# A change to a kernel

A Trainium2 kernel in raw Bass. Each change is traced through the code before it is run; then its result is given, and at the end why.

## The inputs

From the reference program:

~~~python
kernel_name = 'mk_adj_ffn_d2_adj_r2_1c24be'
~~~

The reference program's inputs, by name, type and shape:

~~~text
x: float32 [4096, 128]
adj: float32 [4096, 4096]
L0_gnn_W_in1: float32 [128, 256]
L0_gnn_b_in1: float32 [256]
L0_gnn_W_out1: float32 [256, 256]
L0_gnn_b_out1: float32 [256]
L0_gnn_W_self1: float32 [128, 256]
L0_gnn_b_self1: float32 [256]
L0_gnn_g1: float32 [256]
L0_gnn_be1: float32 [256]
L0_gnn_W_in2: float32 [256, 128]
L0_gnn_b_in2: float32 [128]
L0_gnn_W_out2: float32 [128, 128]
L0_gnn_b_out2: float32 [128]
L0_gnn_W_self2: float32 [256, 128]
L0_gnn_b_self2: float32 [128]
L0_gnn_g2: float32 [128]
L0_gnn_be2: float32 [128]
L0_ffn_gate_w: float32 [128, 8]
L0_ffn_gate_b: float32 [8]
L0_ffn_w1: float32 [8, 128, 512]
L0_ffn_b1: float32 [8, 512]
L0_ffn_w2: float32 [8, 512, 128]
L0_ffn_b2: float32 [8, 128]
L1_gnn_W: float32 [128]
L1_ffn_route_id: int32 [64]
L1_ffn_Wi: float32 [256, 128]
L1_ffn_bi: float32 [256]
L1_ffn_Wr: float32 [2, 16, 256, 256]
L1_ffn_br: float32 [2, 16, 256]
L1_ffn_Ws: float32 [2, 1, 256, 256]
L1_ffn_bs: float32 [2, 1, 256]
L1_ffn_Wo: float32 [128, 256]
L1_ffn_bo: float32 [128]
~~~

## The kernel

This version passes the check below. Parts that the changes do not touch are left out, as marked.

~~~python
from contextlib import ExitStack
import concourse.bass as bass
from concourse import mybir
F32 = mybir.dt.float32
BF16 = mybir.dt.bfloat16
I8 = mybir.dt.int8
I32 = mybir.dt.int32
U32 = mybir.dt.uint32
ALU = mybir.AluOpType
ACT = mybir.ActivationFunctionType
AX = mybir.AxisListType
ds = bass.ds
# ... lines 13 to 15 left out
DH = 256
NT = N // P
# ... lines 18 to 20 left out
HT = NT // 2
HALF = HT * BW
# ... lines 23 to 31 left out
CHUNKS = ((0, 1), (1, 3), (3, 6), (6, 10), (10, 14), (14, 18), (18, 24), (24, 32))
FIRST = 1
# ... lines 34 to 40 left out
SB = BW // SEG
KH = DH // P
L2 = 2
SH = SB // 2
# ... lines 45 to 59 left out
def build(nc, A, out):
    ctx = ExitStack()
    with ctx:
# ... lines 63 to 180 left out
        SLICE = 4
        NS = L2 * E2 // SLICE
        def slice_of(i):
            l, c = i // (NS // L2), i % (NS // L2)
            return ring[0][l][:, c * SLICE * KH * DH:(c + 1) * SLICE * KH * DH].rearrange("p (e n) -> p e n", e=SLICE, n=KH * DH)
        STORED = ((), (), (0,), (1,), (2, 3), (4,), (5, 6), (7,))
        HC = D // 2
        NQ = NT // 2
        QP = NQ // 4
        SW = BW // 2
        tf = [ring[0][0][:, NQ * HC * i:NQ * HC * (i + 1)] for i in range(4)]
        T1, T2, T3, T4n = [v.rearrange("p (q c) -> p q c", q=NQ, c=HC) for v in tf]
        def form_buffer(v):
            return v.rearrange("p (q c) -> p q c", q=QP, c=SW)
        at = 4 * NQ * HC
# ... lines 196 to 207 left out
        rows_of = S.rearrange("p (q j d c) -> p q j d c", q=NQ, j=2, d=2, c=HC)
        B11, B12, B21, B22 = rows_of[:, :, 0, 0, :], rows_of[:, :, 0, 1, :], rows_of[:, :, 1, 0, :], rows_of[:, :, 1, 1, :]
# ... lines 210 to 339 left out
        s_yin = [sem(f"s_yin{c}") for c in range(len(CHUNKS))]
# ... lines 341 to 344 left out
        s_hid2 = sem("s_hid2")
        s_quart3 = sem("s_quart3")
        s_agg3 = sem("s_agg3")
        s_tform = sem("s_tform")
# ... lines 349 to 365 left out
        s_wkept = sem("s_wkept")
# ... lines 367 to 392 left out
        def cols_of(k):
            return slice(blk(k) * BW, (blk(k) + 1) * BW)
        ticks = {nc.sync: sem("tick_sp"), nc.scalar: sem("tick_act"), nc.gpsimd: sem("tick_pool"), nc.vector: sem("tick_dve")}
        def alone(eng):
            eng.sem_inc(ticks[eng], 1)
# ... lines 398 to 408 left out
        def _(sp):
# ... lines 410 to 465 left out
            def refill2(j, slot):
                for n, q in enumerate(ORDER2):
# ... lines 468 to 481 left out
            for n, q in enumerate(ORDER2):
# ... lines 483 to 495 left out
            for n, q in enumerate(ORDER2):
# ... lines 497 to 514 left out
            for e in range(2, E1):
# ... lines 516 to 522 left out
                for i in STORED[e]:
                    sp.wait_ge(s_pre, i + 1)
                    alone(sp)
                    sp.dma_start(w_d[SLICE * i:SLICE * (i + 1)].rearrange("e p n -> p e n"), slice_of(i)).then_inc(s_wkept, 16)
            for par in range(2):
                sp.wait_ge(s_sc2[par], 16 * CT * E1 // 2)
            for c, (lo, hi) in enumerate(CHUNKS):
# ... lines 530 to 548 left out
            sp.wait_ge(s_wkept, 16 * NS)
# ... lines 550 to 575 left out
        def _(act):
# ... lines 577 to 623 left out
            def step2(k, slot, rnd, prev, nxt):
# ... lines 625 to 629 left out
                if k in BY_ROWS:
                    for t in range(BT):
                        act.wait_ge(s_gate_part, (k - 1) * BT + t + 1)
                        alone(act)
                        for i in range(E1 // 2):
                            some = gate_part[t % 2][:, i * D:(i + 1) * D]
                            at = t * E1 + i
                            last = nc.scalar.activation(some, some, ACT.Copy, accum_out=lg[:, at:at + 1])
# ... lines 638 to 651 left out
            def expert(e, par):
# ... lines 653 to 656 left out
                if e == E1 - 1:
                    for n, (lo, hi) in enumerate(LPARTS):
# ... lines 659 to 673 left out
            for c, (lo, hi) in enumerate(CHUNKS):
                if c >= FIRST:
# ... lines 676 to 680 left out
                    last.then_inc(s_hid2, 1)
# ... lines 682 to 763 left out
        def _(pool):
# ... lines 765 to 783 left out
            for c, (lo, hi) in enumerate(XPARTS):
# ... lines 785 to 840 left out
            for i in range(E1 // 2):
                for par in range(2):
                    for n, (lo, hi) in enumerate(parts_of(2 * i + par)):
# ... lines 844 to 849 left out
            for c, (lo, hi) in enumerate(CHUNKS):
# ... lines 851 to 853 left out
                if c < FIRST:
                    power.then_inc(s_rstd3, 1)
                else:
                    power.then_inc(s_pow3, 1)
                    pool.wait_ge(s_pow3, c - FIRST + 1)
# ... lines 859 to 874 left out
            for h in range(2):
                some = slice(h * H2, (h + 1) * H2)
                inv_sqrt(H2, mv8[:, some, 1], s_mv4, NB + h, s_rstd4, first_power + NB + h, ve[:, some], rstd[:, some])
# ... lines 878 to 880 left out
        def _(dve):
# ... lines 882 to 895 left out
            def normalise_x(c):
                dve.wait_ge(s_rstd0, c + 1)
                alone(dve)
                for t in range(*XPARTS[c]):
                    tile = S[:, t * D:t * D + LAST]
                    last = nc.vector.tensor_scalar(tile, tile, mv0[:, 2 * t:2 * t + 1], rstd0[:, t:t + 1], ALU.subtract, ALU.mult)
# ... lines 902 to 918 left out
            def mask_block(slot, th, tmp):
                for h in range(2):
                    with dve.Fori(0, HT) as t:
# ... lines 922 to 956 left out
            def masked_products(k):
# ... lines 958 to 964 left out
                with dve.Fori(0, D) as d:
                    nc.vector.memset(fix_acc, 0.0)
                    dve.drain()
                    for h in range(2):
                        with dve.Fori(0, HT) as t:
                            nc.vector.scalar_tensor_tensor(fix_acc, ring[slot_of(k)][h][:, ds(t * BW, BW)],
                                                           S[:, ds(t * D + d + h * HT * D, 1)], fix_acc, ALU.mult, ALU.add)
# ... lines 972 to 991 left out
            def scales(k):
                slot = k % 2
                tb = slice(blk(k) * BT, (blk(k) + 1) * BT)
# ... lines 995 to 1009 left out
            def self_rows(k):
                for u in range(2):
                    dve.wait_ge(s_self, k * 2 + u + 1)
                    alone(dve)
                    some = slice(u * 2 * DH, (u + 1) * 2 * DH)
                    nc.vector.tensor_copy(z1[:, some], O[u][:, :]).then_inc(s_zpre, 1)
# ... lines 1016 to 1029 left out
            def layer2_inputs(k):
                dve.drain()
                for u in range(2):
# ... lines 1033 to 1035 left out
                    cols = slice(blk(k) * BW + u * 2 * D, blk(k) * BW + (u + 1) * 2 * D)
# ... lines 1037 to 1047 left out
            def column_sums(k):
                last32 = slice(P - 32, P)
# ... lines 1050 to 1061 left out
            def fold_weights():
                dve.wait_ge(s_wts, 16 * len(WEIGHTS))
                alone(dve)
                for kk in range(KH):
                    nc.vector.tensor_scalar(t_in1d[:, kk * P:(kk + 1) * P], t_in1T[:, kk * P:(kk + 1) * P],
                                            t_in1T[:, kk * P + LAST:kk * P + LAST + 1], None, ALU.subtract)
# ... lines 1068 to 1118 left out
            def normed_rows(x1, tiles_of):
                for t in tiles_of:
                    nc.vector.tensor_scalar(rows[:, t * ROW:t * ROW + D], x1[t], mv8[:, t, 0:1], rstd[:, t:t + 1], ALU.subtract, ALU.mult)
            def add_branch(k):
# ... lines 1123 to 1127 left out
                for t in range(BT):
                    c = slice(t * D, (t + 1) * D)
# ... lines 1130 to 1134 left out
                for t in range(BT):
                    nc.vector.scalar_tensor_tensor(ot[t], ot[t], mv8[:, t, 0:1], g2, ALU.subtract, ALU.mult)
# ... lines 1137 to 1146 left out
            def gate_products(k, x1, t):
                half = E1 // 2
                x1_t = x1[t].unsqueeze(1).to_broadcast([P, half, D])
# ... lines 1150 to 1155 left out
                nc.vector.tensor_tensor(tiles(gate_part[t % 2], half), x1_t, tiles(gate_rows[:, 0:half * D], half), ALU.mult).then_inc(s_gate_part, 1)
                nc.vector.tensor_tensor(tiles(gate_part[2], half), x1_t, tiles(gate_rows[:, half * D:E1 * D], half), ALU.mult)
                dve.drain()
                nc.vector.tensor_reduce(lg[:, t * E1 + half:(t + 1) * E1], tiles(gate_part[2], half), AX.X, ALU.add)
                dve.drain()
            def route(k):
# ... lines 1162 to 1185 left out
                nc.vector.tensor_tensor(shift, gbc, shift, ALU.subtract)
# ... lines 1187 to 1204 left out
                nc.vector.tensor_tensor(e3(lg), e3(lg), bce(lmax), ALU.subtract).then_inc(s_l2, 1)
# ... lines 1206 to 1323 left out
            def add_self(i):
                l = i // (NS // L2)
# ... lines 1326 to 1334 left out
            for e in range(E1):
                expert(e, e % 2, e // 2 if e >= 2 else None)
                if e + 2 < E1:
                    tags(e + 2, e % 2)
                if e + 4 < NS:
                    add_self(e + 4)
            dve.wait_ge(s_wts3, 16 * len(F2_INPUTS))
            for l in range(L2):
                for kk in range(KH):
                    lm = l * KH + kk
                    nc.vector.tensor_scalar(b_r[:, lm * E2:(lm + 1) * E2], b_r[:, lm * E2:(lm + 1) * E2], b_s[:, lm:lm + 1], None, ALU.add)
            dve.drain().then_inc(s_fin2, 1)
            def add_y(c):
                cols = slice(CHUNKS[c][0] * D, CHUNKS[c][1] * D)
                dve.wait_ge(s_yin[c], 16)
                nc.vector.tensor_tensor(R[:, cols], R[:, cols], S[:, cols], ALU.add)
            def moments_y(c):
                lo, hi = CHUNKS[c]
                add_y(c)
                dve.drain()
                for t in range(lo, hi):
                    nc.vector.bn_stats(st6[:, 6 * (t - lo):6 * (t - lo) + 6], R[:, t * D:(t + 1) * D])
                dve.drain()
                for t in range(lo, hi):
                    last = nc.vector.bn_aggr(mv3[:, 2 * t:2 * t + 2], st6[:, 6 * (t - lo):6 * (t - lo) + 6])
                dve.drain()
                last = nc.vector.tensor_scalar(ve3[:, lo:hi], tiles(mv3, NT, 2)[:, lo:hi, 1], LN_EPS, None, ALU.add)
                if c >= FIRST:
                    last = nc.vector.tensor_scalar(nm3[:, lo:hi], tiles(mv3, NT, 2)[:, lo:hi, 0], -1.0, None, ALU.mult)
                last.then_inc(s_mv3, 1)
                dve.drain()
            moments_y(0)
            for c in range(1, len(CHUNKS)):
                moments_y(c)
                if c == FIRST:
                    for first in range(FIRST):
                        dve.wait_ge(s_rstd3, first + 1)
                        alone(dve)
                        for t in range(*CHUNKS[first]):
                            tc = slice(t * D, (t + 1) * D)
                            last = nc.vector.tensor_scalar(S[:, tc], R[:, tc], mv3[:, 2 * t:2 * t + 1], rstd3[:, t:t + 1], ALU.subtract, ALU.mult)
                        last.then_inc(s_hid, 1)
            def raw_rows(k, g):
                dve.wait_ge(s_wu, (k - 1) * (L2 * SB) + (g + 1) * SH)
                alone(dve)
                if g >= 2:
                    dve.wait_ge(s_rt, (k - 1) * NG + g - 1)
                    alone(dve)
                nc.vector.tensor_copy(raw[g % 2], LB[g][:, :]).then_inc(s_rc, 1)
            def relu_rows(k, g):
                l, s = g * SH // SB, g * SH % SB
                dve.wait_ge(s_rt, (k - 1) * NG + g + 1)
                alone(dve)
                for m in range(KH):
                    src = (T, PA)[g % 2][m][:, 0:SH * SEG]
                    bias = b_last[:, l * KH + m, s:s + SH].unsqueeze(2).to_broadcast([P, SH, SEG])
                    add = nc.vector.tensor_tensor(tiles(group_rows(g, m), SH, SEG), tiles(src, SH, SEG), bias, ALU.add)
                    if m == 0:
                        add.then_inc(s_la, 1)
                dve.drain()
                rows = group_rows(g, KH - 1)
                nc.vector.tensor_scalar(rows, rows, 0.0, None, ALU.max).then_inc(s_lv, 1)
            def last_hn3():
                x3 = x3_of(NB)
                for h in range(2):
                    at = slice(h * HW, (h + 1) * HW)
                    dve.wait_ge(s_oTt, NB + 1 + h)
                    alone(dve)
                    nc.vector.tensor_tensor(x3[:, at], O[h][:, at], R[:, ds((NB - 1) * BW + h * HW, HW)], ALU.add)
                    dve.drain()
                    stats(lambda t: x3[:, t * D:(t + 1) * D], (h + 1) * H2, h * H2).then_inc(s_mv4, 1)
                for h in range(2):
                    dve.wait_ge(s_rstd4, NB + h)
                    alone(dve)
                    for t in range(h * H2, (h + 1) * H2):
                        c = slice(t * D, (t + 1) * D)
                        last = nc.vector.tensor_scalar(hn3[:, c], x3[:, c], mv8[:, t, 0:1], rstd[:, t:t + 1], ALU.subtract, ALU.mult)
                    last.then_inc(s_hn3, 1)
                out_rows3(NB - 1)
                dve.wait_ge(s_bl, 1)
                alone(dve)
                for l in range(L2):
                    for g in (2 * l, 2 * l + 1):
# ... lines 1418 to 1434 stand in the diff
                dve.wait_ge(s_ring[1][qq], b * 16 + 128)
                alone(dve)
                if c >= 2:
                    dve.wait_ge(s_quart3, 3 + c - 1)
                    alone(dve)
                nc.vector.tensor_tensor(S1[c % 2], q21, q22, ALU.add).then_inc(s_form, 1)
            def cross_forms(b, qq):
                q11, q12, q21, q22 = parts(qq)
                nc.vector.tensor_tensor(q21, q11, q21, ALU.subtract).then_inc(s_form, 1)
                dve.drain()
            def second_forms(b, qq):
                c = (b - 1) * 4 + qq
                q11, q12, q21, q22 = parts(qq)
                nc.vector.tensor_tensor(S2[c % 2], S1[c % 2], q11, ALU.subtract).then_inc(s_form, 1)
                dve.drain()
            def third_forms(b, qq):
                c = (b - 1) * 4 + qq
                q11, q12, q21, q22 = parts(qq)
                nc.vector.tensor_tensor(S4[c % 2], q12, S2[c % 2], ALU.subtract).then_inc(s_form, 1)
            def add_cross(b):
                dve.wait_ge(s_e, b)
                alone(dve)
                nc.vector.tensor_tensor(Fh, PA[0][:, SW:BW], Eh, ALU.add)
                dve.drain()
                nc.vector.tensor_tensor(Eh[HC:P, :], Eh[HC:P, :], Ex[HC:P, :], ALU.add).then_inc(s_f, 1)
                dve.drain()
            def both_halves(b):
                dve.wait_ge(s_fx, b)
                alone(dve)
                nc.vector.tensor_tensor(Fh, Fh, Fx, ALU.add)
                dve.drain()
                nc.vector.tensor_scalar(Fh, Fh, w_g[:, 0:1], None, ALU.mult)
                dve.drain()
            def add_outer(b):
                dve.wait_ge(s_quart3, quarters_done(b, 3))
                alone(dve)
                nc.vector.scalar_tensor_tensor(Eh[HC:P, :], PA[1][HC:P, SW:BW], w_g[HC:P, 0:1], Eh[HC:P, :], ALU.mult, ALU.add)
                dve.wait_ge(s_oTt, b + 1)
                alone(dve)
                if b < NB - 1:
                    nc.vector.scalar_tensor_tensor(oT[:, SW:BW], PA[1][:, SW:BW], w_g[:, 0:1], Fh, ALU.mult, ALU.add)
                    dve.drain()
                    nc.vector.scalar_tensor_tensor(oT[:, 0:SW], PA[1][:, 0:SW], w_g[:, 0:1], Eh, ALU.mult, ALU.add).then_inc(s_oT, 1)
                else:
                    dve.drain()
                    for half, some in ((Eh, slice(0, SW)), (Fh, slice(SW, BW))):
                        nc.vector.scalar_tensor_tensor(oT[:, some], PA[1][:, some], w_g[:, 0:1], half, ALU.mult, ALU.add).then_inc(s_oT, 1)
            def aggregate_rows(k):
                x3 = x3_of(k)
                dve.wait_ge(s_oTt, k + 1)
                alone(dve)
                nc.vector.tensor_tensor(x3, SM[:, :], R[:, ds((k - 1) * BW, BW)], ALU.add).then_inc(s_x3, 1)
                dve.drain()
                stats(lambda t: x3[:, t * D:(t + 1) * D], BT).then_inc(s_mv4, 1)
            def normed(k):
                x3 = x3_of(k)
                dve.wait_ge(s_rstd4, k)
                alone(dve)
                for t in range(BT):
                    c = slice(t * D, (t + 1) * D)
                    last = nc.vector.tensor_scalar(hn3[:, c], x3[:, c], mv8[:, t, 0:1], rstd[:, t:t + 1], ALU.subtract, ALU.mult)
                last.then_inc(s_hn3, 1)
            def out_rows3(k):
                dve.wait_ge(s_x3b, k)
                alone(dve)
                if k > 1:
                    dve.wait_ge(s_stored, (k - 1) * 16)
                    alone(dve)
                dve.wait_ge(s_fin, k)
                alone(dve)
                nc.vector.tensor_tensor(ob, (PA[0] if k == NB - 1 else SR)[:, :], x3_of(k), ALU.add).then_inc(s_out, 1)
                dve.drain()
            def second_layer_rows(k):
                raw_rows(k, 2)
                raw_rows(k, 3)
            def first_layer_rows(k):
                raw_rows(k, 0)
                raw_rows(k, 1)
            def split_step(k):
                if k > 1:
                    add_outer(k - 1)
                    third_forms(k, 0)
                sum_forms(k, 1)
                cross_forms(k, 1)
                second_forms(k, 1)
                third_forms(k, 1)
                aggregate_rows(k)
                sum_forms(k, 2)
                cross_forms(k, 2)
                normed(k)
                if k == NB - 1:
                    second_layer_rows(k - 1)
                second_forms(k, 2)
                third_forms(k, 2)
                sum_forms(k, 3)
                if 1 < k < NB - 1:
                    second_layer_rows(k - 1)
                cross_forms(k, 3)
                second_forms(k, 3)
                third_forms(k, 3)
                if k < NB - 1:
                    sum_forms(k + 1, 0)
                    if k > 1:
                        out_rows3(k - 1)
                    cross_forms(k + 1, 0)
                    add_cross(k)
                    raw_rows(k, 0)
                    second_forms(k + 1, 0)
                    raw_rows(k, 1)
                    both_halves(k)
                else:
                    first_layer_rows(k)
                    out_rows3(k - 1)
# ... lines 1548 to 1558 stand in the diff
            last_hn3()
            dve.wait_ge(s_x3b, NB)
            alone(dve)
            dve.wait_ge(s_stored, (NB - 1) * 16)
            alone(dve)
            for h in range(2):
                at = slice(h * BW // 2, (h + 1) * BW // 2)
                dve.wait_ge(s_fin, NB + h)
                alone(dve)
                nc.vector.tensor_tensor(ob[:, at], T[h][:, at], x3_of(NB)[:, at], ALU.add).then_inc(s_out, 1)
            dve.drain()
        @block.tensor
        def _(pe):
            def weight_products():
                pe.wait_ge(s_wprep, 1)
                pe.wait_ge(s_const, 2)
                nc.tensor.matmul(SR[:, 0:DH], minus, t_s1, start=True, stop=False)
                nc.tensor.matmul(SR[:, 0:DH], at_last, t_b1, start=False, stop=True)
                for kk in range(KH):
                    nc.tensor.matmul(O[0][:, 0:DH], t_in1d[:, kk * P:(kk + 1) * P], t_out1[:, kk * DH:(kk + 1) * DH], start=kk == 0, stop=kk == KH - 1)
                for kk in range(KH):
                    nc.tensor.matmul(O[1][:, kk * D:(kk + 1) * D], t_in2T[:, kk * P:(kk + 1) * P], t_out2, start=True, stop=True)
                nc.tensor.matmul(O[1][:, 2 * D:3 * D], t_bin2, t_out2, start=True, stop=True).then_inc(s_wprod, 1)
            def keep_warm(n, moving, bank):
                for _ in range(n):
                    nc.tensor.matmul(bank[:, :], ident[:, :], moving, start=True, stop=True)
            def empty_cols(k):
                pe.wait_ge(s_diag, k + 1)
                nc.tensor.matmul(SM[:, 2 * BT:2 * BT + 1], onesb[:, :], bad, start=True, stop=True)
                nc.tensor.matmul(SR[:, :], onesb[:, :], empties, start=True, stop=True).then_inc(s_erow, 1)
            def products(X, slot, lo, hi, s_quarter, order=range(NT), bank=None):
                out_T = PA[slot if bank is None else bank]
                for n in range(lo, hi):
                    t = order[n]
                    mm = nc.tensor.matmul(out_T[:, :], X[:, t * D:(t + 1) * D], ring[slot][t // HT][:, (t % HT) * BW:(t % HT + 1) * BW],
                                          start=n == 0, stop=n == NT - 1)
                    if n % QT == QT - 1 and n < NT - 1:
                        mm.then_inc(s_quarter, 1)
                return mm
            def products1(k, lo, hi):
                slot = slot_of(k)
                for t in range(lo, hi):
                    if k == 0:
                        for c, (first, _) in enumerate(XPARTS):
                            if t == first:
                                pe.wait_ge(s_hn, c + 1)
                    if k == 0 and t % QT == 0:
                        pe.wait_ge(s_half[t // QT], 16)
                    elif k == 0 and t % BT == 0:
                        pe.wait_ge(s_ring[slot][t // QT], 16)
                    elif t % QT == 0:
                        pe.wait_ge(s_ring[slot][t // QT], (k // 2 + 1) * 16)
                    mm = nc.tensor.matmul(PA[k % 2][:, :], S[:, t * D:(t + 1) * D], ring[slot][t // HT][:, (t % HT) * BW:(t % HT + 1) * BW],
                                          start=t == 0, stop=t == NT - 1)
                return mm
            def self_rows(k):
                pe.wait_ge(s_wready, 1)
                pe.wait_ge(s_hT, k + 1)
                for t in range(BT):
                    if k > 0 and t % 2 == 0:
                        pe.wait_ge(s_u2u, (k - 1) * 2 + t // 2 + 1)
                    mm = nc.tensor.matmul(O[t // 2][:, t % 2 * DH:(t % 2 + 1) * DH], hT[k % 2][:, t * P:(t + 1) * P], W_s1, start=True, stop=True)
                    if t % 2 == 1:
                        mm.then_inc(s_self, 1)
            def out_rows(k):
                pe.wait_ge(s_aT, k + 1)
                for t in range(BT):
                    if t % 2 == 0:
                        pe.wait_ge(s_zpre, k * 2 + t // 2 + 1)
                    nc.tensor.matmul(O[t // 2][:, t % 2 * DH:(t % 2 + 1) * DH], aT[:, t * P:(t + 1) * P], W_io, start=True, stop=True).then_inc(s_o1, 1)
            def turn_h(k):
                if k >= 1:
                    pe.wait_ge(s_hT, k)
                if k >= 2:
                    pe.wait_ge(s_h1T, k - 1)
                for t in range(BT):
                    at = blk(k) * BW + t * P
                    last = nc.tensor.transpose(T[0][:, t * P:(t + 1) * P], S[:, at:at + P], ident[:, :])
                last.then_inc(s_hTp, 1)
            def turn_z(k):
# ... lines 1639 to 1792 left out
            def products3(k, bank, lo, hi):
                for t in range(lo, hi):
                    for c, (first, _) in enumerate(CHUNKS):
                        if t == first and k == 0:
                            if c < FIRST:
                                pe.wait_ge(s_hid, c + 1)
                            else:
                                pe.wait_ge(s_hid2, c + 1 - FIRST)
                    if t % QT == 0:
                        pe.wait_ge(s_ring[1][t // QT], k * 16 + 128)
                    mm = nc.tensor.matmul(PA[bank][:, :], S[:, t * D:(t + 1) * D], ring[1][t // HT][:, (t % HT) * BW:(t % HT + 1) * BW],
# ... lines 1804 to 1810 left out
            def first_pairs(k, qq, lo=0, hi=QP):
# ... lines 1812 to 1814 left out
                for q in range(lo, hi):
                    pair(PA[0], slice(0, SW), B11[:, qq * QP + q, :], q11[:, q, :], T2[:, qq * QP + q, :], S2[c % 2][:, q, :],
                         start=qq == 0 and q == 0)
            def cross_pairs(k, qq):
# ... lines 1819 to 1821 left out
                for q in range(0, QP, 2):
                    mm = pair(PA[0], slice(SW, BW), T3[:, qq * QP + q, :], s3[:, q, :], T3[:, qq * QP + q + 1, :], s3[:, q + 1, :])
                if qq == 3:
                    mm.then_inc(s_cross, 1)
            def right_pairs(k, qq, lo=0, hi=QP):
# ... lines 1827 to 1831 left out
                for q in range(lo, hi):
                    pair(PA[1], slice(SW, BW), T4n[:, qq * QP + q, :], q22[:, q, :], T1[:, qq * QP + q, :], S1[c % 2][:, q, :],
                         start=qq == 0 and q == 0)
            def left_pairs(k, qq, lo=0, hi=QP):
# ... lines 1836 to 1838 left out
                for q in range(lo, hi):
                    mm = pair(PA[1], slice(0, SW), B21[:, qq * QP + q, :], q12[:, q, :], B22[:, qq * QP + q, :], S4[c % 2][:, q, :])
# ... lines 1841 to 1846 left out
                last.then_inc(s_oTt, 1)
            def turn_hn3_half(h):
                pe.wait_ge(s_hn3, NB + h)
                pe.wait_ge(s_l, (NB - 1) * NG - 1 + h)
                for t in range(h * H2, (h + 1) * H2):
                    last = nc.tensor.transpose(T[h][:, t * P:(t + 1) * P], hn3[:, t * P:(t + 1) * P], ident[:, :])
                last.then_inc(s_hn3p, 1)
            def h0_half(h):
                pe.wait_ge(s_hT3, NB + h)
                for m in range(KH):
                    last = nc.tensor.matmul(O[h][:, m * HW:(m + 1) * HW], w_i[:, m * P:(m + 1) * P], hT3[:, h * HW:(h + 1) * HW], start=True, stop=True)
                last.then_inc(s_h0p, 1)
            def turn_sum(k):
                pe.wait_ge(s_oT, k + 2)
                if k > 1:
                    pe.wait_ge(s_rc, (k - 2) * NG + 2)
                for t in range(BT):
                    last = nc.tensor.transpose(SM[:, t * P:(t + 1) * P], oT[:, t * P:(t + 1) * P], ident[:, :])
                last.then_inc(s_oTt, 1)
            def turn_hn3(k):
                pe.wait_ge(s_hn3, k)
                for t in range(BT):
                    last = nc.tensor.transpose(SM[:, t * P:(t + 1) * P], hn3[:, t * P:(t + 1) * P], ident[:, :])
                last.then_inc(s_hn3p, 1)
            def h0(k):
                pe.wait_ge(s_hT3, k)
                for m in range(KH):
                    for h in range(2):
                        at = m * P + h * HC
                        last = nc.tensor.matmul(O[m][h * HC:(h + 1) * HC, :], w_i[:, at:at + HC], hT3, start=True, stop=True)
                last.then_inc(s_h0p, 1)
            def routed(k, g):
                l, half = g * SH // SB, g % (SB // SH)
                src = (h_last if k == NB else h_seventh if k == NB - 1 else h_a, h_b)[l]
                if g == 0:
                    pe.wait_ge(s_h0, k)
                    pe.wait_ge(s_out, k if k < NB - 1 else k - 1)
                elif g == 1 and k == NB:
                    pe.wait_ge(s_h0, NB + 1)
                if l == 1:
                    pe.wait_ge(s_l, (k - 1) * NG + g - SB // SH + 1)
                    if k == NB:
                        pe.wait_ge(s_lv, g - SB // SH + 1)
                pe.wait_ge(s_wg[g], 16 * SH * k)
                for pair in range(SH // 2):
                    s0 = half * SH + 2 * pair
                    n0 = l * SB + s0
                    for kk in range(KH):
                        for c in range(2):
                            s = s0 + c
                            mm = nc.tensor.matmul(LB[g][c * SEG:(c + 1) * SEG, pair * DH:(pair + 1) * DH],
                                                  src[:, kk * BW + s * SEG:kk * BW + (s + 1) * SEG],
                                                  wst[n0 + c][:, kk * DH:(kk + 1) * DH], start=kk == 0, stop=kk == KH - 1)
                            if kk == KH - 1:
                                mm.then_inc(s_wu, 1)
            def turn_routed(k, g):
                pe.wait_ge(s_rc, (k - 1) * NG + g + 1)
                if 1 < k < NB and g < 2:
                    pe.wait_ge(s_l, (k - 1) * NG + g - 1)
                for c in range(SH // 2 * KH):
                    last = nc.tensor.transpose(turned(k, g, c // KH, c % KH), raw[g % 2][:, c * P:(c + 1) * P], ident[:, :])
                last.then_inc(s_rt, 1)
            def out_proj(k):
                if k < NB:
                    pe.wait_ge(s_l, k * NG)
                for t in range(BT):
                    if k == NB and t % 2 == 0:
                        pe.wait_ge(s_l, (k - 1) * NG + 3 + t // 2)
                        pe.wait_ge(s_lv, 3 + t // 2)
                    for kk in range(KH):
                        for h in range(2):
                            at = kk * BW + t * P + h * HC
                            mm = nc.tensor.matmul((T[t // 2] if k == NB else PA[0] if k == NB - 1 else SR)[h * HC:(h + 1) * HC, t * D:(t + 1) * D], h_a[:, at:at + HC],
                                                  w_o[:, kk * D:(kk + 1) * D], start=kk == 0, stop=kk == KH - 1)
                    if t == BT - 1 or k == NB and t == 1:
                        mm.then_inc(s_fin, 1)
            def layer(k, l):
                routed(k, 2 * l)
                routed(k, 2 * l + 1)
            def turn_layer(k, l):
# ... lines 1927 to 1933 stand in the diff
                cross_pairs(k, 0)
                right_pairs(k, 0)
                turn_sum(k)
                if k > 1:
                    turn_layer(k - 1, 0)
                left_pairs(k, 0)
                right_pairs(k, 1)
                first_pairs(k, 1)
                if k < NB - 1:
                    cross_pairs(k, 1)
                    left_pairs(k, 1)
                    if k > 1:
                        layer(k - 1, 1)
                    right_pairs(k, 2)
                    turn_hn3(k)
                    if k > 1:
                        turn_layer(k - 1, 1)
                    first_pairs(k, 2)
                    h0(k)
                    cross_pairs(k, 2)
                    left_pairs(k, 2)
                    if k > 1:
                        out_proj(k - 1)
                    first_pairs(k, 3)
                    cross_pairs(k, 3)
                    layer(k, 0)
                    right_pairs(k, 3)
                    left_pairs(k, 3)
                else:
                    layer(k - 1, 1)
                    cross_pairs(k, 1)
                    left_pairs(k, 1)
                    turn_hn3(k)
                    turn_layer(k - 1, 1)
                    right_pairs(k, 2)
                    h0(k)
                    first_pairs(k, 2)
                    layer(k, 0)
                    cross_pairs(k, 2)
                    left_pairs(k, 2)
                    turn_layer(k, 0)
                    out_proj(k - 1)
                    first_pairs(k, 3)
                    cross_pairs(k, 3)
                    layer(k, 1)
                    right_pairs(k, 3)
                    left_pairs(k, 3)
                    turn_layer(k, 1)
            def last3(k):
                turn_sum_half(0)
                turn_sum_half(1)
                keep_warm(3, S[:, 0:BW], PA[1])
                turn_hn3_half(0)
                keep_warm(1, S[:, 0:BW], PA[1])
                turn_hn3_half(1)
                h0_half(0)
                h0_half(1)
                out_proj(NB - 1)
                layer(k, 0)
                turn_routed(k, 0)
                turn_routed(k, 1)
                layer(k, 1)
                turn_routed(k, 2)
                turn_routed(k, 3)
                out_proj(k)
            pe.wait_ge(s_oT, 1)
            products3(0, 1, 0, NT).then_inc(s_agg3, 1)
            for k in SPLIT:
                split_block(k)
            last3(NB)
def kernel(**inputs):
    import numpy as _np
    import concourse.bacc as _bacc
    from concourse import mybir as _mybir
    from concourse.bass_utils import run_bass_kernel_spmd as _run
    g = {k: _np.asarray(v) for k, v in inputs.items()}
    def cols(M):
        return M.reshape(NT, P, NB, BW).transpose(2, 1, 0, 3).reshape(NB, P, NT * BW)
    def bc(v):
        return _np.broadcast_to(v.reshape(1, -1), (P, v.size))
    def by_part(W):
        return W.reshape(-1, P, W.shape[1]).transpose(1, 0, 2)
    def rep(v):
        return _np.broadcast_to(v.reshape(-1, P).T[:, :, None], (P, v.size // P, P)).reshape(P, -1)
    L = {
        "x": g["x"],
        "adj_cols": cols(g["adj"]),
        "adjT_cols": cols(g["adj"].T),
        "x_cols": g["x"].reshape(NT, P, D).transpose(1, 0, 2).reshape(P, NT * D),
        "first_weights": _np.concatenate([
            by_part(_np.ascontiguousarray(g["L0_gnn_W_in1"].T)).reshape(P, -1), by_part(g["L0_gnn_W_out1"]).reshape(P, -1),
            g["L0_gnn_W_in2"].T, g["L0_gnn_W_out2"], rep(g["L0_gnn_b_in2"]), bc(g["L0_gnn_b_self2"]), g["L0_gnn_W_self1"],
            g["L0_gnn_b_in1"].reshape(KH, P).T], axis=1),
        "first_biases": _np.stack([g["L0_gnn_b_out1"], g["L0_gnn_b_self1"]]),
        "b_out2_bc": bc(g["L0_gnn_b_out2"]),
        "W_self2": by_part(g["L0_gnn_W_self2"]),
# ... lines 2030 to 2060 left out
~~~

## The check

Each version is built for the chip and then run in the instruction-level simulator with its race detector on. The run must end, and the outputs must be finite and agree with the reference within bounds. A version can fail by a data race, a semaphore race, a deadlock, NaN or inf, wrong values, a read of memory that it has not written, or a refusal by the build. The simulator fills memory that was never written with NaN and refuses most reads of bytes that still belong to an earlier tile.

## Change 1, to the kernel above

~~~diff
--- before.py
+++ after.py
@@ -1418,17 +1418,20 @@
                         raw_rows(NB, g)
                     for g in (2 * l, 2 * l + 1):
                         relu_rows(NB, g)
-            def row_forms():
-                dve.wait_ge(s_wkept, 16 * NS)
-                alone(dve)
-                dve.wait_ge(s_hid2, len(CHUNKS) - FIRST)
-                alone(dve)
-                nc.vector.tensor_tensor(T1, B12, B11, ALU.subtract)
-                nc.vector.tensor_tensor(T3, B22, B12, ALU.subtract)
-                dve.drain()
-                nc.vector.tensor_tensor(T2, B22, T1, ALU.subtract)
-                dve.drain()
-                nc.vector.tensor_tensor(T4n, B21, T2, ALU.subtract).then_inc(s_tform, 1)
+            def row_forms(half):
+                some = slice(half * NQ // 2, (half + 1) * NQ // 2)
+                needed = [c for c, (lo, hi) in enumerate(CHUNKS) if lo < (half + 1) * HT][-1]
+                if half == 0:
+                    dve.wait_ge(s_wkept, 16 * NS)
+                    alone(dve)
+                dve.wait_ge(s_hid2, needed - FIRST + 1)
+                alone(dve)
+                nc.vector.tensor_tensor(T1[:, some, :], B12[:, some, :], B11[:, some, :], ALU.subtract)
+                nc.vector.tensor_tensor(T3[:, some, :], B22[:, some, :], B12[:, some, :], ALU.subtract)
+                dve.drain()
+                nc.vector.tensor_tensor(T2[:, some, :], B22[:, some, :], T1[:, some, :], ALU.subtract)
+                dve.drain()
+                nc.vector.tensor_tensor(T4n[:, some, :], B21[:, some, :], T2[:, some, :], ALU.subtract).then_inc(s_tform, 1)
             def sum_forms(b, qq):
                 c = (b - 1) * 4 + qq
                 q11, q12, q21, q22 = parts(qq)
@@ -1548,11 +1551,11 @@
                     add_cross(k)
                     both_halves(k)
                     second_layer_rows(k)
-            row_forms()
+            row_forms(0)
             sum_forms(1, 0)
             cross_forms(1, 0)
             second_forms(1, 0)
-            third_forms(1, 0)
+            row_forms(1)
             for k in SPLIT:
                 split_step(k)
             add_outer(NB - 1)
@@ -1927,7 +1930,7 @@
                 turn_routed(k, 2 * l)
                 turn_routed(k, 2 * l + 1)
             def split_block(k):
-                pe.wait_ge(s_tform, 1)
+                pe.wait_ge(s_tform, 1 if k == 1 else 2)
                 if k > 1:
                     pe.wait_ge(s_f, k - 1)
                 first_pairs(k, 0)
~~~

### Trace

1. The hunks in order.
 - Hunk 1: `row_forms()` becomes `row_forms(half)`. It touches T1, T2, T3, T4n (ring[0][0]), the B views of S, the waits on `s_wkept` and `s_hid2`, and `s_tform`, now incremented once per half.
 - Hunk 2: before the SPLIT loop, `row_forms()` becomes `row_forms(0)`, and `third_forms(1, 0)` is replaced by `row_forms(1)`. It touches S4[0] and `s_form`.
 - Hunk 3: `split_block` on the tensor queue waits `s_tform` for 1 at k == 1 and for 2 afterwards.

2. Shapes. CHUNKS ends at 32, so NT = 32, NQ = 16, QP = 4 and HT = 16. `some` is q 0..7, then q 8..15. In `rows_of`, row q is the tile pair 2q, 2q+1, so half 0 reads tiles 0..15 and half 1 reads tiles 16..31. Indexing `[:, some, :]` on a 3-D view only narrows the middle dimension, so the operands are ordinary SBUF tensor_tensor operands starting at the same partition.

3. Does half 0 read rows of S that are not yet normalised? `needed` is the last chunk with lo < 16. The lows are 0,1,3,6,10,14,18,24, so it is index 5, (14, 18). The wait is `s_hid2 >= 5`, and chunks 1..5 are five increments, made in order by one engine. Half 1 has lo < 32, so index 7 and a wait for 7. Chunk 0 is written by the vector queue itself, with later `dve.drain()` calls in `moments_y`. All the rows are covered.

4. Are T1..T4n overwritten while a store still reads ring[0]? `row_forms(0)` waits `s_wkept >= 16 * NS`, all stores, and `row_forms(1)` follows on the same queue. Inside each half, T1 is drained before T2 reads it, and T2 before T4n reads it. No gap appears.

5. Hunk 3: can block 1 read the upper half of T before `row_forms(1)`? With `s_tform >= 1`, quarters 0 and 1 use q 0..7, which half 0 wrote. Quarter 2 needs q 8..15. Its pairs use forms such as S1 from `sum_forms(1, 2)`, which the vector queue issues after `row_forms(1)`, with drains in `cross_forms(1, 1)` and `second_forms(1, 1)` between. The waits at the heads of the pair functions are left out, but a wait that covers a quarter-2 form also covers T.

6. Where does `third_forms(1, 0)` run now? The old prologue called it. `split_step` contains `if k > 1:` with `add_outer(k - 1)` and `third_forms(k, 0)` under it. For k = 1 that branch is skipped, and the step begins with `sum_forms(1, 1)`. Nothing else printed calls third_forms for b = 1, qq = 0. Is the call perhaps hidden inside `row_forms(1)`? Its body is printed in full and writes only T1, T3, T2 and T4n. The call is gone.

7. Two losses follow. S4[0] is not given q12 - S2[0] for c = 0, yet `left_pairs(1, 0)` still reads `S4[c % 2]` with B22. And `s_form` loses one increment, because `third_forms` ends in `.then_inc(s_form, 1)`.

8. Counting `s_form`. Before: sum, cross, second, third gave 1, 2, 3, 4 for quarter 0, then 5..8, and so on. With NB blocks and split blocks 1..NB-1 the total was 16(NB-1). Now quarter 0 gives 1..3, quarter 1 gives 4..7, and the total is 16(NB-1) - 1. The final `third_forms(NB - 1, 3)` is the last increment, and `left_pairs(NB - 1, 3)` consumes its S4. In the passing version that reader must be ordered behind it, which on this counter means the full total. The exact wait lines of `left_pairs` are left out; this is the only semaphore that `third_forms` increments.

9. Does it stop early instead? `left_pairs(1, 0)` needs 4, now reached by `sum_forms(1, 1)`. That op waits on its ring quarter; c = 1 skips the `s_quart3` wait, so it proceeds. `first_pairs(1, 1)` needs 7, met by `third_forms(1, 1)`. `left_pairs(1, 1)` needs 8, met by `sum_forms(1, 2)`, which waits `s_quart3 >= 4`, a count from the quarter-0 pairs issued earlier. `aggregate_rows(1)` in between needs `turn_sum(1)`, which the tensor queue issues before `left_pairs(1, 0)`. No cycle.

10. A block border. `left_pairs(1, 3)` needs 16, met by `sum_forms(2, 0)`, which the vector queue issues in step 1 after `third_forms(1, 3)` and which waits `s_quart3 >= 6`, from quarter 2. `first_pairs(2, 0)` needs 19, now met by `third_forms(2, 0)`, behind `add_outer(1)`, which waits for block 1's last quarter, already issued. Middle blocks repeat this pattern: every wait is met one op later than before.

11. The last trip. In step NB-1 the vector queue issues `third_forms(k, 3)`, giving 16(NB-1) - 1, then `first_layer_rows` and no further form. `left_pairs(NB - 1, 3)` wants 16(NB-1). It blocks; `add_outer(NB - 1)` then waits for ever on `s_quart3`, since that quarter is never reported. No later form op supplies the missing count.

12. Does the stale S4[0] read fail first? The buffer's bytes were likely written and are finite. Its allocation lines are left out. The values would be wrong but are compared only at the end. The next write of S4[0], `third_forms(1, 2)`, follows a `s_quart3` wait behind `left_pairs(1, 0)`, so no race arises. The shifted waits are only later, all on one in-order queue, so no semaphore race is indicated.

13. Weighing. The half split is sound, but a dropped form starves a counter by one on every schedule. The forecast is that the run stops with the tensor queue waiting on `s_form` in the last split block. Wrong values from the stale S4[0] would come second if the end were ever reached; a NaN is possible only if that buffer holds one.

Verdict before the run: it deadlocks (chance of passing: 2 in 100).

### Result

The version deadlocked.

~~~text
DeadlockException: Deadlock detected!
simulate(): machine quiescent with 40 timeline(s) still parked — deadlock:
  The program has branches, so an instruction said to be still to come may never run.
  Core 0: PE is stuck at I-14509 (Matmult, kernel.py:1812): s_form (Sem212) i
~~~

## Trying a fix

Steps 6, 8 and 11 found it: `third_forms(1, 0)` is gone. PE, I-14509, is parked on `s_form` (Sem212); the message is cut before its counts. Line 1812, 1809 before the three added lines, is likely inside `pair`. The form belongs before `row_forms(1)`, with its increment.

~~~diff
--- before.py
+++ after.py
@@ -1556,4 +1556,5 @@
             cross_forms(1, 0)
             second_forms(1, 0)
+            third_forms(1, 0)
             row_forms(1)
             for k in SPLIT:
~~~

Quarter 0 again gives four `s_form` increments and S4[0] is written after the drain in `second_forms(1, 0)`, so every later count returns to its old value. `row_forms(1)` comes before the quarter 2 forms, with drains between, so PE should find the upper halves of T1 to T4n ready. The remaining risk is a left-out wait that does not cover those halves, or a race on the second `s_tform` increment; both look small. Chance of passing: 92 in 100.

The patched version passed the check.

The run confirms that the restored call, with its increment and its `S4[0]` data, ends the deadlock with outputs within bounds; the patched version was not run on a chip. The patch cures the fault and keeps the half split and the early `s_tform` release. Placing line 1812 inside `pair` was a guess at left-out lines: the message names only a Matmult at that line, and that it is `pair`'s stays unconfirmed.

## Why change 1 failed

The deciding rule comes from the code: every increment that a wait counts on must be issued. Before the change, the prologue's own call supplied block 1, quarter 0, which the `if k > 1:` guard in `split_step` skips. The Trainium skill's page "Debugging Trainium Hangs" lists unsatisfiable semaphore waits as a cause of hangs, so a chip would be expected to hang too (not run).

The trace in hindsight. Steps 6 to 8 decided it: the missing call, then the total one short; step 11 places the stop.

Step 5 is false in "Quarter 2 needs q 8..15": QP is 4, so quarter 2 is q 8..11 and quarter 3 is q 12..15. Its conclusion agrees with the pass of the patched version, which adds no further wait on `s_tform`.

Steps 5 and 8 to 11 rest on left-out wait lines, and step 12 on the left-out allocation of `S4`. The pass shows that the missing call caused the deadlock; it does not confirm which pair call was parked.

The unfilled `S4[0]` of steps 7 and 12 is mended by the same line in the patched version. No run showed its wrong values separately.

To carry over. When a hand-unrolled prologue call is replaced, check whether the loop's first trip makes that call under a guard such as `if k > 1:`, and recount its semaphore to the final wait, since later increments can hide the shortfall until then.
